# Four attention layers with expert feed-forward layers over a 16x64x512 input

A Trainium2 kernel in raw Bass, and a series of changes to it. Each change is traced through the code, then its result is given.

The kernel keeps the activation `x` in SBUF as eight tiles of 128 rows and runs four attention layers, each followed by a feed-forward layer. Weight blocks are loaded by DMA, the scalar engine copies out a high part, gpsimd subtracts it to get a low part, and the tensor engine multiplies high and low parts in three matmuls per product. In `attend` the tensor engine fills PSUM banks in the order of `lay.uses`, the scalar and vector engines empty them, and the vector engine does the softmax steps other than the exponential and adds the results to `x`. Each engine has its own program, and named semaphores order them; inside the dynamic loops `done` turns a turn and an index into a count, after `prime` has added one turn's worth in advance. `x_added` counts the additions to `x` made by the first attention layer and by the feed-forward layers.

## The inputs

The reference program's inputs, by name, type and shape:

~~~text
x: float32 [16, 64, 512]
ctx_4096: float32 [16, 64, 512]
mask_BxSxS2_ff0: float32 [16, 64, 64]
mask_1x1xSxS2_ff0: float32 [1, 1, 64, 64]
L0_xattn_Wq_w: float32 [512, 512]
L0_xattn_Wq_b: float32 [512]
L0_xattn_Wk_w: float32 [512, 512]
L0_xattn_Wk_b: float32 [512]
L0_xattn_fn_w: float32 [512]
L0_xattn_qn_w: float32 [512]
L0_xattn_kn_w: float32 [512]
L0_ffn_base_W: float32 [512, 512]
L0_ffn_gate_W: float32 [28, 512]
L0_ffn_lora_A: float32 [28, 8, 512]
L0_ffn_lora_B: float32 [28, 512, 8]
L1_xattn_wq: float32 [512, 4096]
L1_xattn_wk: float32 [512, 1024]
L1_xattn_wv: float32 [512, 1024]
L1_xattn_wo: float32 [4096, 512]
L1_ffn_weight_packed: int32 [8192, 16]
L1_ffn_weight_scale: float16 [8192, 1]
L1_ffn_weight_var_mask: bool [8192]
L1_ffn_bias: float32 [512]
L2_xattn_Wq: float32 [4096, 512]
L2_xattn_Wk: float32 [1024, 512]
L2_xattn_Wv: float32 [1024, 512]
L2_xattn_Wo: float32 [512, 4096]
L2_xattn_q_norm_w: float32 [128]
L2_xattn_k_norm_w: float32 [128]
L2_ffn_router_w: float32 [4, 512]
L2_ffn_A: float32 [4, 16, 512]
L2_ffn_B: float32 [4, 512, 16]
L3_xattn_Wq: float32 [512, 4096]
L3_xattn_Wk: float32 [512, 512]
L3_xattn_Wv: float32 [512, 512]
L3_xattn_Wo: float32 [4096, 512]
L3_ffn_W_base: float32 [512, 512]
L3_ffn_b_base: float32 [512]
L3_ffn_A_w: float32 [16, 512]
L3_ffn_B_w: float32 [512, 16]
L3_ffn_router_w: float32 [8, 512]
L3_ffn_cores: float32 [8, 16, 16]
~~~

## The kernel

This version passes the check below. Parts that the changes do not touch are left out, as marked.

~~~python
from contextlib import ExitStack
import concourse.bass as bass
import numpy as np
from concourse import mybir
F32 = mybir.dt.float32
F32R = mybir.dt.float32r
F16 = mybir.dt.float16
I32 = mybir.dt.int32
U32 = mybir.dt.uint32
U8 = mybir.dt.uint8
ALU = mybir.AluOpType
ACT = mybir.ActivationFunctionType
AX_X = mybir.AxisListType.X
P = 128
B, S, D = 16, 64, 512
ROWS = B * S
TILES = ROWS // P
KC = D // P
HALVES = 2
HALF = ROWS // HALVES
HD = 128
HEADS = 32
GH = 4
UPW = 256
NEG = -1.0e30
C_ID, C_ONE, C_BLK, C_COS, C_SIN, C_IOTA, C_END = 0, 128, 256, 384, 448, 512, 544
W_L0Q, W_L0K, W_BASE0, W_AG0, W_L1Q = 0, 1, 2, 3, 4
GROUPS = HEADS // GH
# ... lines 29 to 36 left out
W_BLOCKS = W_AG3 + 1
KV_BLOCKS = 8 + 8 + 4 + 1
class Layer:
    def __init__(self, name, subs, turns, eps, w_q, w_o, kv):
# ... lines 41 to 45 left out
        for sub in range(subs):
# ... lines 47 to 50 left out
            if sub == 0 and self.wide:
                pre = [("k", src, half) for half in range(HALVES) for src in range(2)]
                pre += [("v", 0, 0), ("v", 1, 0), q[0], ("vt", 0, 0), ("vt", 0, 1)]
                pre += [("v", 0, 1), ("v", 1, 1), q[1], ("vt", 1, 0), ("vt", 1, 1)]
                pre += [q[2], q[3], q[4]]
            elif sub == 0:
                pre = [("k", 0, 0), ("k", 0, 1), ("v", 0, 0), ("v", 0, 1)]
                pre += sq(("k", 0, 0)) + sq(("k", 0, 1))
                pre += [q[0], ("vt", 0, 0), ("vt", 1, 0), q[1]] + sq(q[0]) + [q[2]] + sq(q[1])
                pre += [q[3]] + sq(q[2]) + [q[4]] + sq(q[3])
            else:
                pre = q[0:5]
            fill = [[q[5]] + sq(q[4]), [q[6]] + sq(q[5]), [q[7]] + sq(q[6]), sq(q[7]) + [wo[0]]]
# ... lines 64 to 78 left out
    def emptier(self, use):
        if use[0] == "wo" or (self.rope and use[0] in "kq"):
            return "dve"
        return "act"
    def before(self, use):
        i = self.uses.index(use)
        for back in range(1, self.n + 1):
            if self.bank_of[(i - back) % self.n] == self.bank_of[i]:
                return self.uses[(i - back) % self.n], i - back < 0
# ... lines 88 to 90 left out
class Ffn:
    def __init__(self, name, base, bias, experts, rank, mix, scale):
        self.name, self.base, self.bias, self.experts, self.rank = name, base, bias, experts, rank
        self.mix, self.scale = mix, scale
        self.wide = experts * rank
        self.chunks = 2 if self.wide > P else 1
        self.chunk = self.wide // self.chunks if experts else 0
# ... lines 98 to 101 left out
JOB_CTX, JOB_FEAT = 0, 16
JOB_LN = [8, 24, 32, 40, 48, 56, 64, 72]
def build(nc, a, out):
    with ExitStack() as ctx:
        def sb(name, cols, dt=F32):
            return ctx.enter_context(nc.sbuf_tensor(name, [P, cols], dt))
        def sem(name):
            return ctx.enter_context(nc.semaphore(name))
        ps = [ctx.enter_context(nc.psum_tensor(f"bank{i}", [P, 512], F32)) for i in range(8)]
# ... lines 111 to 172 left out
        mT = q_sb[:, 1536:1792].rearrange("p (b r) -> p b r", b=2)
        packed = q_sb[:, 1280:2304].bitcast(I32)
        nib = q_sb[:, 2304:3328].bitcast(I32)
        nibf = tmp_sb[:, :]
        wsc = q_sb[:, 3328:4096]
        scale16 = k_sb[:, 1040:1552].bitcast(F16)
        mask_words = k_sb[:, 1552:1808].bitcast(I32)
        mask8 = mask_words.bitcast(U8)
        sc_f = v_sb[:, 512:1536]
        xn = s_sb[:, :].rearrange("p (b d) -> p b d", b=2)
        s_const = sem("consts_loaded")
        s_eps = sem("eps_written")
        s_x = sem("x_loaded")
        s_ctx = sem("ctx_loaded")
# ... lines 187 to 199 left out
        def layer_sems(lay):
            names = "full ev_act ev_dve s_full s_read s_max s_shift exp s_sum s_rec p_ready t_full pt_ready o_full o_hi o_lo"
            names += " roped" if lay.rope else ""
            names += " r_tmp r_ready normed" if lay.norm else ""
            made = {k: sem(f"{lay.name}_{k}") for k in names.split()}
            per = {k: lay.tiles for k in made}
            per.update(full=lay.n, ev_act=len(lay.by_act), ev_dve=len(lay.by_dve))
            per.update(roped=len(lay.roped), r_tmp=len(lay.normed), r_ready=len(lay.normed), normed=len(lay.normed))
            return made, per
# ... lines 209 to 212 left out
        added_before = {"L0": 0, "F0": 8, "F1": 16, "F2": 24, "F3": 32}
        def done(lay, name, turn, k):
            per = big[lay.name][1][name]
            return turn * per + (per + k)
        def prime(eng, lay, names):
            for k in names.split():
                if k in big[lay.name][0]:
                    eng.sem_inc(big[lay.name][0][k], big[lay.name][1][k])
        block = ctx.enter_context(nc.Block())
        @block.sync
        def _(sp):
            sp.dma_start(c_nat, a["ctx"]).then_inc(s_ctx, 16)
            sp.dma_start(w_raw[:, :], a["w"][0]).then_inc(w_loaded, 16)
            sp.dma_start(x, a["x"]).then_inc(s_x, 16)
            sp.dma_start(kv_raw[:, :], a["kv"][0]).then_inc(kv_loaded, 16)
            sp.dma_start(m1_sb[:, :], a["m1"]).then_inc(s_mask, 16)
            sp.dma_start(m2_sb[:, :], a["m2"]).then_inc(s_mask, 16)
            with sp.Fori(1, W_BLOCKS) as n:
                sp.wait_ge(w_split, n)
                sp.dma_start(w_raw[:, :], a["w"][bass.ds(n, 1), :, :].rearrange("a p n -> (a p) n")).then_inc(w_loaded, 16)
            for t in range(TILES):
                sp.wait_ge(x_added, added_before["F3"] + t + 1)
                sp.dma_start(out[t], x[:, t, :]).then_inc(s_out, 16)
            sp.wait_ge(s_out, 16 * TILES)
        @block.gpsimd
        def _(pool):
            pool.memset(eps5, 1e-5)
            pool.memset(eps6, 1e-6).then_inc(s_eps, 1)
            def low_w(n, dst):
                pool.wait_ge(w_hi, n + 1)
                for c in range(4):
                    cols = slice(c * 512, (c + 1) * 512)
                    last = nc.gpsimd.tensor_tensor(dst[1][:, cols], w_raw[:, cols], dst[0][:, cols].bitcast(F32), ALU.subtract)
                last.then_inc(w_split, 1)
            def low_kv(n):
                pool.wait_ge(kv_hi, n + 1)
                for c in range(2):
                    cols = slice(c * 512, (c + 1) * 512)
                    last = nc.gpsimd.tensor_tensor(kv_t[1][:, cols], kv_raw[:, cols], kv_t[0][:, cols].bitcast(F32), ALU.subtract)
                last.then_inc(kv_split, 1)
            low_w(W_L0Q, wq_t)
            low_w(W_L0K, wo_t)
            low_kv(0)
            low_w(W_BASE0, wq_t)
            low_w(W_AG0, wo_t)
            low_w(W_L1Q, wq_t)
            for lay in (L1, L2, L3):
                with pool.Fori(0, lay.turns) as g:
                    for sub in range(lay.subs):
                        n = g * (2 * lay.subs) + 2 * sub
                        low_w(n + lay.w_o, wo_t)
                        low_w(n + (lay.w_o + 1), wq_t)
                        if sub == lay.subs - 1:
                            low_kv(g + (lay.kv + 1))
                if lay is L2:
                    low_w(W_AG2, wo_t)
            low_w(W_AG3, wo_t)
        @block.scalar
        def _(act):
            steps = [0]
            def step(ins):
                steps[0] += 1
                ins.then_inc(act_step, 1)
                act.wait_ge(act_step, steps[0])
            def high_w(n, dst):
                act.wait_ge(w_loaded, n * 16 + 16)
                nc.scalar.activation(dst[0][:, :], w_raw[:, :], ACT.Copy).then_inc(w_hi, 1)
            def high_kv(n):
                act.wait_ge(kv_loaded, n * 16 + 16)
                nc.scalar.activation(kv_t[0][:, :], kv_raw[:, :], ACT.Copy).then_inc(kv_hi, 1)
            def high_turned(n, dst):
                act.wait_ge(tr_full, n + 1)
                nc.scalar.activation(dst, ps[n % 2][:, :].rearrange("p (c r) -> p c r", c=KC), ACT.Copy).then_inc(tr_hi, 1)
            def rows_of(parts_, t):
                return parts_[0][:, :, t * P:(t + 1) * P]
            def norm_x(phase):
                act.wait_ge(ln_var, phase + 1)
                nc.scalar.activation(rstd, mv[:, :, 1], ACT.Ln, bias=eps5).then_inc(ln_tmp, 1)
                act.wait_ge(ln_tmp, phase + 1)
                nc.scalar.activation(rstd, rstd, ACT.Exp, scale=-0.5).then_inc(ln_rstd, 1)
                for t in range(TILES):
                    high_turned(JOB_LN[phase] + t, rows_of(xT, t))
            nc.scalar.preload_act_table_set("natural_log_exp_and_others")
            act.dma_start(cst[:, :], a["cst"]).then_inc(s_const, 16)
            act.dma_start(qk_raw, a["qkw"]).then_inc(s_const, 16)
            for row, name in ((bq_row, "bq"), (bk_row, "bk"), (fn_row, "fn")):
                act.dma_start(row, a[name].partition_broadcast(P)).then_inc(s_const, 16)
            high_w(W_L0Q, wq_t)
            act.wait_ge(s_ctx, 16)
            for t in range(TILES):
                nc.scalar.activation(tmp_sb[:, 0:D], c_nat[:, t, :], ACT.Square, accum_out=feat_ss[:, t:t + 1]).then_inc(z["ss_c"], 1)
                act.wait_ge(z["ss_c"], t + 1)
            act.wait_ge(s_eps, 1)
# ... lines 306 to 313 left out
            def l0_p_copy(t):
                act.wait_ge(z["pt_full"], t + 1)
                if t >= 2:
                    act.wait_ge(z["av_full"], t - 1)
                nc.scalar.activation(pt_sb[:, (t % 2) * 512:(t % 2) * 512 + P], ps[6][:, P:2 * P], ACT.Copy).then_inc(z["pt_ready"], 1)
            for i in range(TILES + 3):
                if i < TILES:
                    high_turned(JOB_FEAT + i, oT[0][:, i % 4, :, :])
                if 0 <= i - 2 < TILES:
                    t = i - 2
                    act.wait_ge(z["s_read"], 3 * (t + 1))
                    nc.scalar.activation(s_sb[:, (t % 2) * 512:(t % 2) * 512 + P], s_sb[:, (t % 2) * 512:(t % 2) * 512 + P],
                                         ACT.Exp, accum_out=sm[:, t % 2, 0:1]).then_inc(z["exp"], 1)
                if i < TILES:
                    for j in range(2):
                        act.wait_ge(z["qb"], 2 * i + j + 1)
                        nc.scalar.activation(tmp_sb[:, j * D:(j + 1) * D], qk_rows[:, i % 2, j, :], ACT.Square,
                                             accum_out=ss0[:, i % 2, j:j + 1]).then_inc(z["ss"], 1)
                    act.wait_ge(z["ss"], 2 * i + 2)
                    step(nc.scalar.activation(r0[:, i % 2, :], ss0[:, i % 2, :], ACT.Ln, scale=1.0 / D, bias=eps6))
                    nc.scalar.activation(r0[:, i % 2, :], r0[:, i % 2, :], ACT.Exp, scale=-0.5).then_inc(z["r"], 1)
# ... lines 335 to 340 left out
                if 0 <= i - 2 < TILES:
                    l0_p_copy(i - 2)
            def ffn_act(f, phase):
                fs = ffn[f.name]
                for i in range(TILES + 3):
                    if i < TILES and f.experts:
                        act.wait_ge(fs["d"], i + 1)
                        if f.mix:
                            nc.scalar.activation(g1[:, 0:f.experts], g1[:, 0:f.experts], ACT.Exp, accum_out=gate_a).then_inc(fs["e"], 1)
                        else:
                            nc.scalar.activation(gate_e, gate_d, ACT.Exp).then_inc(fs["e"], 1)
# ... lines 352 to 364 left out
            def load_extra(f, n):
                if f.experts:
                    src = a[f"up{f.name}"]
                    act.dma_start(up_w[0:src.shape[0], 0:src.shape[1], :], src).then_inc(extra_loaded, 16)
                if f.mix:
                    act.dma_start(cores, a["cores"]).then_inc(extra_loaded, 16)
                if f.bias:
                    act.dma_start(bias_row, a[f"bias{f.name}"].partition_broadcast(P)).then_inc(extra_loaded, 16)
# ... lines 373 to 380 left out
            def attend(lay, phase):
# ... lines 382 to 385 left out
                with act.Fori(0, lay.turns) as g:
                    def wait(name, k):
                        act.wait_ge(own[name], done(lay, name, g, k))
                    def full(use):
                        wait("full", lay.uses.index(use) + 1)
                    def empty(use):
                        if lay.emptier(use) != "act":
                            return
                        full(use)
                        bank = ps[lay.bank_of[lay.uses.index(use)]]
                        kind = use[0]
                        if kind in "kv":
                            src, half = (use[1], use[2]) if lay.wide else (0, use[2])
                            if lay.wide:
                                inp = bank[:, :].rearrange("p (b r) -> p b r", r=S)
                                area = (k_sb if kind == "k" else vT_sb)[:, :].rearrange("p (b r) -> p b r", r=2 * S)
                                first = 8 * half if kind == "k" else 0
                                dst = area[:, first:first + 8, src * S:(src + 1) * S]
                                if kind == "v" and half == 1:
                                    full(("vt", 0, 1))
                            else:
                                inp, dst = bank[:, :], (k_sb if kind == "k" else vT_sb)[:, half * HALF:(half + 1) * HALF]
                        elif kind == "vt":
                            at = (2 * use[1] + use[2]) if lay.wide else use[1]
                            inp, dst = bank[:, :], v_sb[:, at * 512:(at + 1) * 512]
                        elif kind == "q":
                            inp, dst = bank[:, :].rearrange("p (b r) -> p b r", r=S), qT[:, 8 * use[2]:8 * use[2] + 8, use[3], :]
                        else:
                            m = lay.normed.index(use)
                            r = m1_sb[:, (m % 2) * 512:(m % 2) * 512 + 512]
                            wait("normed", m - 1)
                            nc.scalar.activation(r, bank[:, :], ACT.Ln, scale=1.0 / HD, bias=eps5).then_inc(own["ev_act"], 1)
                            wait("ev_act", lay.by_act.index(use) + 1)
                            nc.scalar.activation(r, r, ACT.Exp, scale=-0.5).then_inc(own["r_ready"], 1)
                            return
                        ins = nc.scalar.activation(dst, inp, ACT.Copy)
                        if lay.norm and kind in "kq":
                            m = lay.normed.index(("ss",) + use)
                            before = lay.normed[m - 2]
                            wait("full", lay.uses.index(before) + 1 - (lay.n if m < 2 else 0))
                            ins = nc.scalar.activation(tmp_sb[:, (m % 2) * 512:(m % 2) * 512 + 512], bank[:, :], ACT.Square)
                        ins.then_inc(own["ev_act"], 1)
                    for sub in range(lay.subs):
                        n = g * (2 * lay.subs) + 2 * sub
# ... lines 430 to 437 left out
                        for i in range(len(lay.fill[sub])):
# ... lines 439 to 441 left out
                            if 0 <= i - 1 < TILES:
# ... lines 443 to 446 left out
                                nc.scalar.activation(pt_sb[:, (t % 2) * 512:(t % 2) * 512 + w], ps[5][:, 0:w], ACT.Copy)\
                                    .then_inc(own["pt_ready"], 1)
                            if i < TILES:
                                t = sub * TILES + i
                                wait("s_shift", t + 1)
                                w = 4 * lay.keys
                                sv = s_sb[:, (t % 2) * 512:(t % 2) * 512 + w]
                                nc.scalar.activation(sv, sv, ACT.Exp, scale=scale).then_inc(own["exp"], 1)
                            if 0 <= i - 2 < TILES:
                                t = sub * TILES + i - 2
# ... lines 457 to 461 left out
                                else:
                                    wait("full", lay.uses.index(("wo", lay.subs - 1, i + 2)) + 1 - lay.n)
                                for b in range(2):
                                    ins = nc.scalar.activation(oT[0][:, t % 4, :, b * S:(b + 1) * S],
                                                               ps[6 + b][:, 0:GH * S].rearrange("p (h r) -> p h r", h=GH), ACT.Copy)
                                ins.then_inc(own["o_hi"], 1)
                            if i == 0 and sub == 0:
                                kv_next(g + (lay.kv + 1))
# ... lines 470 to 474 left out
            def kv_next(n):
                act.wait_ge(kv_split, n)
                act.dma_start(kv_raw[:, :], a["kv"][bass.ds(n, 1), :, :].rearrange("a p n -> (a p) n")).then_inc(kv_loaded, 16)
            attend(L1, 2)
            act.wait_ge(big["L1"][0]["ev_dve"], done(L1, "ev_dve", L1.turns - 1, len(L1.by_dve)))
            act.dma_start(packed, a["packed"]).then_inc(extra_loaded, 16)
            act.dma_start(scale16, a["scale16"]).then_inc(extra_loaded, 16)
            act.dma_start(mask_words, a["mask8"]).then_inc(extra_loaded, 16)
            load_extra(F1, 0)
            norm_x(3)
            for part in range(2):
                act.wait_ge(f1_w_ready, part + 1)
                for c in range(2):
                    ins = nc.scalar.activation(wo[0][:, 2 * c + part, :], nibf[:, c * D:(c + 1) * D], ACT.Copy)
                ins.then_inc(f1_w_hi, 1)
            act.wait_ge(x_added, 3 * TILES)
            attend(L2, 4)
            act.wait_ge(big["L2"][0]["ev_dve"], done(L2, "ev_dve", L2.turns - 1, len(L2.by_dve)))
            load_extra(F2, 0)
            norm_x(5)
            high_w(W_AG2, wo_t)
            ffn_act(F2, 5)
            act.wait_ge(x_added, 4 * TILES)
            attend(L3, 6)
            act.wait_ge(big["L3"][0]["ev_dve"], done(L3, "ev_dve", L3.turns - 1, len(L3.by_dve)))
            load_extra(F3, 0)
            norm_x(7)
# ... lines 502 to 504 left out
        def _(dve):
            steps = [0]
            def step(ins):
                steps[0] += 1
                ins.then_inc(dve_step, 1)
                return ins
            def settle():
                dve.wait_ge(dve_step, steps[0])
            def low_turned(n, dst):
                dve.wait_ge(tr_hi, n + 1)
                nc.vector.tensor_tensor(dst[1], ps[n % 2][:, :].rearrange("p (c r) -> p c r", c=KC), dst[0].bitcast(F32),
                                        ALU.subtract).then_inc(tr_lo, 1)
            def rows_of(parts_, t):
                return [p[:, :, t * P:(t + 1) * P] for p in parts_]
            def norm_x(phase):
                for t in range(TILES):
                    step(nc.vector.bn_stats(stats[:, 6 * t:6 * t + 6], x[:, t, :]))
                settle()
                for t in range(TILES):
                    ins = nc.vector.bn_aggr(mv[:, t, :], stats[:, 6 * t:6 * t + 6])
                ins.then_inc(ln_var, 1)
                dve.wait_ge(ln_rstd, phase + 1)
                for i in range(TILES + 1):
                    if i < TILES:
                        if i >= 2:
                            dve.wait_ge(tr_full, JOB_LN[phase] + i - 1)
                        nc.vector.tensor_scalar(xn[:, i % 2, :], x[:, i, :], mv[:, i, 0:1], rstd[:, i:i + 1],
                                                ALU.subtract, ALU.mult).then_inc(xn_ready, 1)
                    if i >= 1:
                        low_turned(JOB_LN[phase] + i - 1, rows_of(xT, i - 1))
# ... lines 535 to 545 left out
            for i in range(TILES + 4):
# ... lines 547 to 573 left out
                if 0 <= i - 3 < TILES:
                    t = i - 3
                    dve.wait_ge(z["av_full"], t + 1)
                    nc.vector.tensor_tensor(x[:, t, :], ps[7][:, :], x[:, t, :], ALU.add).then_inc(x_added, 1)
                if i < TILES:
                    dve.wait_ge(z["r"], i + 1)
# ... lines 580 to 626 left out
                settle()
                nc.vector.tensor_tensor(hm[:, t % 2, 0:e * r].rearrange("p (e r) -> p e r", e=e),
                                        lg[:, 0:r].unsqueeze(1).to_broadcast([P, e, r]),
                                        g1[:, 0:e].unsqueeze(2).to_broadcast([P, e, r]), ALU.mult).then_inc(fs["hm_ready"], 1)
            def ffn_dve(f, extra):
                fs = ffn[f.name]
                if 0 < f.experts < 8 and not f.mix:
                    step(nc.vector.memset(lg[:, f.experts:8], -3.0e38))
                for i in range(TILES + 4):
                    if i < TILES and f.experts:
                        dve.wait_ge(fs["g_full"], i + 1)
                        if i >= 2:
                            dve.wait_ge(fs["ht_full"], i - 1)
                        (gates_all if f.mix else gates_top2)(f, i, fs, ps[2 + i % 2])
                    if 0 <= i - 4 < TILES:
                        t = i - 4
                        dve.wait_ge(fs["b_full"], t + 1)
                        if f.bias:
                            dve.wait_ge(extra_loaded, extra)
                            step(nc.vector.tensor_tensor(x[:, t, :], x[:, t, :], bias_row, ALU.add))
                            settle()
                        nc.vector.tensor_tensor(x[:, t, :], ps[4 + t % 2][:, :], x[:, t, :], ALU.add).then_inc(x_added, 1)
            def attend(lay, phase):
                own, per = big[lay.name]
                prime(dve, lay, "ev_dve s_read s_max s_shift s_sum s_rec p_ready o_lo roped normed")
                dve.wait_ge(x_added, TILES * (phase // 2 + 1))
                norm_x(phase)
                if not lay.wide:
                    dve.wait_ge(s_mask, 32)
                with dve.Fori(0, lay.turns) as g:
                    def wait(name, k):
                        dve.wait_ge(own[name], done(lay, name, g, k))
                    def full(use):
                        wait("full", lay.uses.index(use) + 1)
                    def batches(ap):
                        return ap.rearrange("p (b r) -> p b r", r=S)
                    def table(c, rows):
                        return cst[rows, c:c + S].unsqueeze(1).to_broadcast([rows.stop - rows.start, HALF // S, S])
                    def rope(bank, dst, use):
                        wait("roped", lay.roped.index(use))
                        ta, tb = tmp_sb[:, 0:512], tmp_sb[:, 512:1024]
                        nc.vector.tensor_tensor(batches(ta), batches(bank[:, :]), table(C_COS, slice(0, P)), ALU.mult)
                        for lo, hi in ((0, 64), (64, 0)):
                            ins = nc.vector.tensor_tensor(batches(tb[lo:lo + 64, :]), batches(bank[hi:hi + 64, :]),
                                                          table(C_SIN, slice(hi, hi + 64)), ALU.mult)
                        ins.then_inc(own["ev_dve"], 1)
                        wait("ev_dve", lay.by_dve.index(use) + 1)
                        nc.vector.tensor_tensor(dst, batches(ta), batches(tb), ALU.add).then_inc(own["roped"], 1)
                    def empty(use):
                        kind = use[0]
                        if kind == "ss":
                            m = lay.normed.index(use)
                            wait("r_ready", m + 1)
                            r = m1_sb[:, (m % 2) * 512:(m % 2) * 512 + 512]
                            if use[1] == "k":
                                kk = k_sb[:, use[3] * HALF:(use[3] + 1) * HALF]
                                ins = nc.vector.scalar_tensor_tensor(out=kk, in0=kk, scalar=qk_w[:, 4:5], in1=r, op0=ALU.mult, op1=ALU.mult)
                            else:
                                qq = qT[:, 8 * use[3]:8 * use[3] + 8, use[4], :]
                                ins = nc.vector.tensor_tensor(qq, qq, batches(r), ALU.mult)
                            ins.then_inc(own["normed"], 1)
                            return
                        if lay.emptier(use) != "dve":
                            return
                        full(use)
                        bank = ps[lay.bank_of[lay.uses.index(use)]]
                        if kind == "k":
                            rope(bank, batches(k_sb[:, use[2] * HALF:(use[2] + 1) * HALF]), use)
                        elif kind == "q":
                            rope(bank, qT[:, 8 * use[2]:8 * use[2] + 8, use[3], :], use)
                        else:
                            t = use[2]
                            if use[1]:
                                wait("ev_dve", lay.by_dve.index(("wo", use[1] - 1, t)) + 1)
                            else:
                                wait("ev_dve", lay.by_dve.index(("wo", lay.subs - 1, t)) + 1 - len(lay.by_dve))
                            nc.vector.tensor_tensor(x[:, t, :], bank[:, :], x[:, t, :], ALU.add).then_inc(own["ev_dve"], 1)
                    for sub in range(lay.subs):
                        for use in lay.pre[sub]:
                            empty(use)
                        for i in range(len(lay.fill[sub]) + 1):
                            t = sub * TILES + i
                            w = lay.keys
                            sv = s_sb[:, (t % 2) * 512:(t % 2) * 512 + 4 * w].rearrange("p (j k) -> p j k", j=4)
                            before_scores = [u for u in lay.fill[sub][i - 1] if u[0] == "ss"] if i >= 1 else []
                            for use in before_scores:
                                empty(use)
                            if i < TILES:
                                scores = ps[3 + t % 2][:, :].rearrange("p (j k) -> p j k", j=4)[:, :, 0:w]
                                wait("s_full", t + 1)
                                wait("t_full", t - 1)
                                if lay.wide:
                                    src = scores
                                else:
                                    pair = lambda ap: ap.rearrange("p (h b) k -> p h b k", h=2)
                                    if lay.rope:
                                        m = m1_sb[:, 2 * i * S:2 * (i + 1) * S].rearrange("p (b k) -> p b k", b=2)
                                        m = m.unsqueeze(1).to_broadcast([P, 2, 2, S])
                                        nc.vector.scalar_tensor_tensor(out=pair(sv), in0=pair(scores), scalar=float(HD) ** -0.5,
                                                                       in1=m, op0=ALU.mult, op1=ALU.add).then_inc(own["s_read"], 1)
                                    else:
                                        m = m2_sb[:, :].unsqueeze(1).to_broadcast([P, 4, S])
                                        nc.vector.scalar_tensor_tensor(out=sv, in0=scores, scalar=float(HD) ** -0.5,
                                                                       in1=m, op0=ALU.mult, op1=ALU.add).then_inc(own["s_read"], 1)
                                    wait("s_read", t + 1)
                                    src = sv
                                nc.vector.tensor_reduce(mx[:, t % 2, :], src, AX_X, ALU.max).then_inc(own["s_max"], 1)
                                wait("s_max", t + 1)
                                ins = nc.vector.tensor_tensor(sv, src, mx[:, t % 2, :].unsqueeze(2).to_broadcast([P, 4, w]), ALU.subtract)
                                ins.then_inc(own["s_shift"], 1)
                            if i >= 1:
                                for use in lay.fill[sub][i - 1]:
                                    if use not in before_scores:
                                        empty(use)
                            if i < TILES:
                                wait("exp", t + 1)
                                nc.vector.tensor_reduce(sm[:, t % 2, :], sv, AX_X, ALU.add).then_inc(own["s_sum"], 1)
                                wait("s_sum", t + 1)
                                nc.vector.reciprocal(rc[:, t % 2, :], sm[:, t % 2, :]).then_inc(own["s_rec"], 1)
                                wait("s_rec", t + 1)
                                nc.vector.tensor_tensor(sv, sv, rc[:, t % 2, :].unsqueeze(2).to_broadcast([P, 4, w]), ALU.mult)\
                                    .then_inc(own["p_ready"], 1)
                            if 0 <= i - 2 < TILES:
                                u = t - 2
                                wait("o_hi", u + 1)
                                for b in range(2):
                                    cols = slice(b * S, (b + 1) * S)
                                    ins = nc.vector.tensor_tensor(oT[1][:, u % 4, :, cols],
                                                                  ps[6 + b][:, 0:GH * S].rearrange("p (h r) -> p h r", h=GH),
                                                                  oT[0][:, u % 4, :, cols].bitcast(F32), ALU.subtract)
                                ins.then_inc(own["o_lo"], 1)
                dve.wait_ge(own["ev_dve"], done(lay, "ev_dve", lay.turns - 1, len(lay.by_dve)))
            dve.wait_ge(x_added, TILES)
            norm_x(1)
            ffn_dve(F0, 0)
            attend(L1, 2)
            norm_x(3)
            dve.wait_ge(extra_loaded, 16 * (1 + 4))
            step(nc.vector.tensor_scalar(nibf, mask8, 0.5, 0.5, ALU.mult, ALU.add))
            settle()
# ... lines 767 to 791 left out
        def _(pe):
            def product(dst, lhs, rhs, first, last):
                nc.tensor.matmul(dst, lhs[0], rhs[0], start=first, stop=False)
                nc.tensor.matmul(dst, lhs[0], rhs[1], start=False, stop=False)
                return nc.tensor.matmul(dst, lhs[1], rhs[0], start=False, stop=last)
            def turn(n, src, every_second=False):
                if n >= 2:
                    pe.wait_ge(tr_lo, n - 1)
                for c in range(KC):
                    if every_second:
                        part = src[:, (c // 2) * 256:(c // 2 + 1) * 256].rearrange("p (r s) -> p s r", s=2)[:, c % 2, :]
                    else:
                        part = src[:, c * P:(c + 1) * P]
                    ins = nc.tensor.transpose(ps[n % 2][:, c * P:(c + 1) * P], part, ident)
                ins.then_inc(tr_full, 1)
            def turn_x(phase, every_second=False):
                for t in range(TILES):
                    pe.wait_ge(xn_ready, phase * TILES + t + 1)
                    turn(JOB_LN[phase] + t, xn[:, t % 2, :], every_second)
            def rows(parts_, c, t):
                return [p[:, c, t * P:(t + 1) * P] for p in parts_]
# ... lines 813 to 817 left out
            for i in range(TILES + 4):
# ... lines 819 to 845 left out
                if 0 <= i - 2 < TILES:
                    t = i - 2
                    pe.wait_ge(z["p_ready"], t + 1)
                    nc.tensor.transpose(ps[6][:, P:2 * P], s_sb[:, (t % 2) * 512:(t % 2) * 512 + P], ident).then_inc(z["pt_full"], 1)
                if 0 <= i - 3 < TILES:
                    t = i - 3
                    pe.wait_ge(z["pt_ready"], t + 1)
                    if t >= 1:
                        pe.wait_ge(x_added, t)
                    nc.tensor.matmul(ps[7][:, :], pt_sb[:, (t % 2) * 512:(t % 2) * 512 + P], c_nat[:, t, :], start=True, stop=True)\
                        .then_inc(z["av_full"], 1)
# ... lines 857 to 865 left out
            def ffn_pe(f, phase, w_need, extra):
                fs = ffn[f.name]
                turn_x(phase, f is F1)
                pe.wait_ge(tr_lo, JOB_LN[phase] + TILES)
                base_w = wo if f is F1 else wq
                for i in range(TILES + 4):
# ... lines 872 to 886 left out
                    if 0 <= i - 2 < TILES and f.mix:
                        t = i - 2
                        pe.wait_ge(extra_loaded, extra)
                        pe.wait_ge(fs["ht_ready"], t + 1)
                        if t >= 1:
                            pe.wait_ge(fs["mx_ready"], t)
                        nc.tensor.matmul(ps[7][0:16, 0:P], cores, hT[:, t % 4, 0, :], start=True, stop=True).then_inc(fs["mx_full"], 1)
                    if 0 <= i - 3 < TILES:
                        t = i - 3
                        if t >= 2:
                            pe.wait_ge(x_added, added_before[f.name] + t - 1)
                        bank = ps[4 + t % 2][:, :]
                        if f is F1:
# ... lines 900 to 903 left out
                        if f.experts:
                            pe.wait_ge(extra_loaded, extra)
                            if f.mix:
                                pe.wait_ge(fs["mx_ready"], t + 1)
                                ins = nc.tensor.matmul(bank, mT[0:16, t % 2, :], up_w[0:16, 0, :], start=False, stop=True)
                            else:
                                pe.wait_ge(fs["ht_ready"], t + 1)
                                for c in range(f.chunks):
                                    ins = nc.tensor.matmul(bank, hT[0:f.chunk, t % 4, c, :], up_w[0:f.chunk, c, :],
                                                           start=(not f.base and c == 0), stop=(c == f.chunks - 1))
                        ins.then_inc(fs["b_full"], 1)
            def attend(lay, phase):
                own, per = big[lay.name]
                prime(pe, lay, "full s_full t_full o_full")
                turn_x(phase)
                pe.wait_ge(tr_lo, JOB_LN[phase] + TILES)
                with pe.Fori(0, lay.turns) as g:
                    def wait(name, k):
                        pe.wait_ge(own[name], done(lay, name, g, k))
                    def emptied(use, turns_ago=0):
                        who = lay.emptier(use)
                        these = lay.by_act if who == "act" else lay.by_dve
                        wait(f"ev_{who}", these.index(use) + 1 - turns_ago * len(these))
                    def usable(use):
                        if lay.rope:
                            wait("roped", lay.roped.index(use) + 1)
                        elif lay.norm:
                            wait("normed", lay.normed.index(("ss",) + use) + 1)
                        else:
                            emptied(use)
                    def dense(use):
# ... lines 935 to 938 left out
                        if kind in "kv":
                            src = xT if lay.wide and use[1] == 1 else cT
                            half = use[2]
                            if use == lay.uses[0]:
                                pe.wait_ge(kv_split, g + (lay.kv + 1))
                            for c in range(KC):
                                ins = product(bank[:, :], [p[:, "kv".index(kind), c, :] for p in wkv],
# ... lines 946 to 967 left out
                        else:
                            _, sub, t = use
                            if t == 0:
                                n = g * (2 * lay.subs) + 2 * sub
                                pe.wait_ge(w_split, n + (lay.w_o + 1))
                            wait("o_lo", sub * TILES + t + 1)
                            for h in range(GH):
# ... lines 975 to 1038 left out
def kernel(**inputs):
# ... lines 1040 to 1042 left out
    def tiles(m):
        return np.ascontiguousarray(m.reshape(TILES, P, D).transpose(1, 0, 2))
    def by_input(m):
        wide = np.zeros((D, D), m.dtype)
        wide[:, :m.shape[1]] = m
        return wide.reshape(KC, P, D).transpose(1, 0, 2).reshape(P, KC * D)
    def by_head(m):
        return m.reshape(GH, HD, D).transpose(1, 0, 2).reshape(P, GH * D)
# ... lines 1051 to 1092 left out
    arrays = {
# ... lines 1094 to 1100 left out
        "bk": f["L0_xattn_Wk_b"],
        "fn": f["L0_xattn_fn_w"],
        "m1": np.concatenate([m1, m1]),
        "m2": np.concatenate([m2, m2]),
        "packed": packed.transpose(1, 0, 2).reshape(P, 2 * D),
        "scale16": over(f["L1_ffn_weight_scale"]),
        "mask8": np.ascontiguousarray(over(f["L1_ffn_weight_var_mask"].view(np.uint8))).view(np.int32),
        "biasF1": f["L1_ffn_bias"],
        "biasF3": f["L3_ffn_b_base"],
        "upF0": f["L0_ffn_lora_B"].transpose(0, 2, 1).reshape(2, 112, D).transpose(1, 0, 2),
        "upF2": f["L2_ffn_B"].transpose(0, 2, 1).reshape(64, 1, D),
        "upF3": f["L3_ffn_B_w"].T.reshape(16, 1, D),
        "cores": f["L3_ffn_cores"].reshape(128, 16),
# ... lines 1114 to 1116 left out
    aps = {k: nc.dram_tensor(f"in_{k}", v.shape, mybir.dt.from_np(v.dtype), kind="ExternalInput").ap()
           for k, v in arrays.items()}
    out = nc.dram_tensor("out_x", (TILES, P, D), F32, kind="ExternalOutput").ap()
# ... lines 1120 to 1123 left out
~~~

## The check

Each version is built for the chip and then run in the instruction-level simulator with its race detector on. The run must end, and the outputs must be finite and agree with the reference within bounds. A version can fail by a data race (a PSUM bank conflict among them), a semaphore race, a deadlock, NaN or inf, wrong values, a read of memory that it has not written, or a refusal by the build. The simulator fills memory that was never written with NaN and refuses most reads of bytes that still belong to an earlier tile.

## Change 1, to the kernel above

~~~diff
--- before.py
+++ after.py
@@ -176,8 +176,7 @@
         nibf = tmp_sb[:, :]
         wsc = q_sb[:, 3328:4096]
         scale16 = k_sb[:, 1040:1552].bitcast(F16)
-        mask_words = k_sb[:, 1552:1808].bitcast(I32)
-        mask8 = mask_words.bitcast(U8)
+        mask8 = k_sb[:, 1552:1808].bitcast(U8)
         sc_f = v_sb[:, 512:1536]
         xn = s_sb[:, :].rearrange("p (b d) -> p b d", b=2)
         s_const = sem("consts_loaded")
@@ -237,6 +236,7 @@
         @block.gpsimd
         def _(pool):
             pool.memset(eps5, 1e-5)
+            pool.memset(lg, -3.0e38)
             pool.memset(eps6, 1e-6).then_inc(s_eps, 1)
             def low_w(n, dst):
                 pool.wait_ge(w_hi, n + 1)
@@ -292,7 +292,6 @@
                 nc.scalar.activation(rstd, rstd, ACT.Exp, scale=-0.5).then_inc(ln_rstd, 1)
                 for t in range(TILES):
                     high_turned(JOB_LN[phase] + t, rows_of(xT, t))
-            nc.scalar.preload_act_table_set("natural_log_exp_and_others")
             act.dma_start(cst[:, :], a["cst"]).then_inc(s_const, 16)
             act.dma_start(qk_raw, a["qkw"]).then_inc(s_const, 16)
             for row, name in ((bq_row, "bq"), (bk_row, "bk"), (fn_row, "fn")):
@@ -479,7 +478,7 @@
             act.wait_ge(big["L1"][0]["ev_dve"], done(L1, "ev_dve", L1.turns - 1, len(L1.by_dve)))
             act.dma_start(packed, a["packed"]).then_inc(extra_loaded, 16)
             act.dma_start(scale16, a["scale16"]).then_inc(extra_loaded, 16)
-            act.dma_start(mask_words, a["mask8"]).then_inc(extra_loaded, 16)
+            act.dma_start(mask8, a["mask8"]).then_inc(extra_loaded, 16)
             load_extra(F1, 0)
             norm_x(3)
             for part in range(2):
@@ -630,8 +629,7 @@
                                         g1[:, 0:e].unsqueeze(2).to_broadcast([P, e, r]), ALU.mult).then_inc(fs["hm_ready"], 1)
             def ffn_dve(f, extra):
                 fs = ffn[f.name]
-                if 0 < f.experts < 8 and not f.mix:
-                    step(nc.vector.memset(lg[:, f.experts:8], -3.0e38))
+                base = added_before[f.name]
                 for i in range(TILES + 4):
                     if i < TILES and f.experts:
                         dve.wait_ge(fs["g_full"], i + 1)
@@ -649,7 +647,7 @@
             def attend(lay, phase):
                 own, per = big[lay.name]
                 prime(dve, lay, "ev_dve s_read s_max s_shift s_sum s_rec p_ready o_lo roped normed")
-                dve.wait_ge(x_added, TILES * (phase // 2 + 1))
+                dve.wait_ge(x_added, added_before["L0"] + TILES * (phase // 2))
                 norm_x(phase)
                 if not lay.wide:
                     dve.wait_ge(s_mask, 32)
@@ -708,9 +706,6 @@
                             t = sub * TILES + i
                             w = lay.keys
                             sv = s_sb[:, (t % 2) * 512:(t % 2) * 512 + 4 * w].rearrange("p (j k) -> p j k", j=4)
-                            before_scores = [u for u in lay.fill[sub][i - 1] if u[0] == "ss"] if i >= 1 else []
-                            for use in before_scores:
-                                empty(use)
                             if i < TILES:
                                 scores = ps[3 + t % 2][:, :].rearrange("p (j k) -> p j k", j=4)[:, :, 0:w]
                                 wait("s_full", t + 1)
@@ -736,8 +731,7 @@
                                 ins.then_inc(own["s_shift"], 1)
                             if i >= 1:
                                 for use in lay.fill[sub][i - 1]:
-                                    if use not in before_scores:
-                                        empty(use)
+                                    empty(use)
                             if i < TILES:
                                 wait("exp", t + 1)
                                 nc.vector.tensor_reduce(sm[:, t % 2, :], sv, AX_X, ALU.add).then_inc(own["s_sum"], 1)
@@ -1104,7 +1098,7 @@
         "m2": np.concatenate([m2, m2]),
         "packed": packed.transpose(1, 0, 2).reshape(P, 2 * D),
         "scale16": over(f["L1_ffn_weight_scale"]),
-        "mask8": np.ascontiguousarray(over(f["L1_ffn_weight_var_mask"].view(np.uint8))).view(np.int32),
+        "mask8": over(f["L1_ffn_weight_var_mask"].view(np.uint8)),
         "biasF1": f["L1_ffn_bias"],
         "biasF3": f["L3_ffn_b_base"],
         "upF0": f["L0_ffn_lora_B"].transpose(0, 2, 1).reshape(2, 112, D).transpose(1, 0, 2),
~~~

The change loads `mask8` as bytes, drops the activation-table preload, fills `lg` once from gpsimd, rewrites the vector engine's `x_added` wait in `attend`, and empties every `ss` use in `fill` after the score steps. Two things are to be checked: whether no score that `s_full` announces needs a `normed` count posted only later in that iteration, and whether `norm_x` starts after the preceding FFN's additions to `x` have completed.

`fill[3]` is `sq(q[7]) + [wo[0]]`, and the vector engine empties it at i = 4, posting the `normed` of `q[7]`. `pre` squares `q[0]` to `q[3]` ahead of tile 0, so `q[4]` to `q[7]` make up the half of `qT` that tile 4 needs. The kernel posts that count before `wait("s_full", t + 1)`, the change behind it. In a `lay.norm` layer, where `usable` waits for `normed`, score and count wait for each other. That fault lies inside `dve.Fori`, after `norm_x`.

`x_added` reaches 8 with L0 and 16 with F0. At phase 2 the old wait is 8 * (1 + 1) = 16. The new one is 0 + 8 * 1 = 8, met before `ffn_dve(F0, 0)` starts. The tensor engine's product for t = 7 waits for `added_before[f.name] + t - 1`, which is six F0 additions, and `b_full` passes that on. Nothing covers the last two. By the Trainium skill's VectorE page the drain does not make a same-engine read after write safe, so `bn_stats` reads those tiles of `x` unordered, ahead of any score.

Verdict: it fails with a data race.

Result: the version failed with a data race.

~~~text
RaceCondition: Single-core race (core 0)
READ(x_sb) without proper synchronization with prior op WRITE(x_sb) which is DVE instruction #289, but this READ is only synchronized with DVE instructions through #288.
Prior Instruction I-2214 : DVE TensorTensor wait:S[F0_b_full]>=7 out=[dt.float32@x_sb_set+3072:[[4096, 128], [1, 512]]] in=[dt.float32@bank4_set:[[512, 128], [1, 512]], dt.float32@x_sb_set+3072:[[4096, 128], [1, 512]]] op=AluOpType.add  update:S[x_added]++1
Current Instruction I-2233 : DVE BNStats out=[dt.float32@stats_set+36:[[48, 128], [1, 6]]] in=[dt.float32@x_sb_set+3072:[[4096, 128], [1, 512]]]  update:S[dve_step]++1
~~~

## Change 2, to the kernel above

~~~diff
--- before.py
+++ after.py
@@ -54,7 +54,7 @@
                 pre += [("v", 0, 1), ("v", 1, 1), q[1], ("vt", 1, 0), ("vt", 1, 1)]
                 pre += [q[2], q[3], q[4]]
             elif sub == 0:
-                pre = [("k", 0, 0), ("k", 0, 1), ("v", 0, 0), ("v", 0, 1)]
+                pre = [("k", 0, 0), ("v", 0, 0), ("k", 0, 1), ("v", 0, 1)]
                 pre += sq(("k", 0, 0)) + sq(("k", 0, 1))
                 pre += [q[0], ("vt", 0, 0), ("vt", 1, 0), q[1]] + sq(q[0]) + [q[2]] + sq(q[1])
                 pre += [q[3]] + sq(q[2]) + [q[4]] + sq(q[3])
@@ -218,6 +218,13 @@
             for k in names.split():
                 if k in big[lay.name][0]:
                     eng.sem_inc(big[lay.name][0][k], big[lay.name][1][k])
+        def batches(ap):
+            return ap.rearrange("p (b r) -> p b r", r=S)
+        rope_terms = [[area[:, ROWS + i * HALF:ROWS + (i + 1) * HALF] for i in range(2)] for area in (k_sb, v_sb)]
+        def place_of(use):
+            if use[0] == "k":
+                return batches(k_sb[:, use[2] * HALF:(use[2] + 1) * HALF])
+            return qT[:, 8 * use[2]:8 * use[2] + 8, use[3], :]
         block = ctx.enter_context(nc.Block())
         @block.sync
         def _(sp):
@@ -256,10 +263,26 @@
             low_w(W_BASE0, wq_t)
             low_w(W_AG0, wo_t)
             low_w(W_L1Q, wq_t)
+            def rope_sums(lay, g, uses):
+                own = big[lay.name][0]
+                for use in uses:
+                    if use not in lay.roped:
+                        continue
+                    pool.wait_ge(own["ev_dve"], done(lay, "ev_dve", g, lay.by_dve.index(use) + 1))
+                    ta, tb = rope_terms[lay.roped.index(use) % 2]
+                    nc.gpsimd.tensor_tensor(place_of(use), batches(ta), batches(tb), ALU.add).then_inc(own["roped"], 1)
             for lay in (L1, L2, L3):
+                prime(pool, lay, "roped")
                 with pool.Fori(0, lay.turns) as g:
                     for sub in range(lay.subs):
                         n = g * (2 * lay.subs) + 2 * sub
+                        if lay.rope:
+                            rope_sums(lay, g, lay.pre[sub][:5])
+                            low_w(n + lay.w_o, wo_t)
+                            rope_sums(lay, g, lay.pre[sub][5:] + [u for fill in lay.fill[sub] for u in fill])
+                            low_w(n + (lay.w_o + 1), wq_t)
+                            low_kv(g + (lay.kv + 1))
+                            continue
                         low_w(n + lay.w_o, wo_t)
                         low_w(n + (lay.w_o + 1), wq_t)
                         if sub == lay.subs - 1:
@@ -658,20 +681,17 @@
                         dve.wait_ge(own[name], done(lay, name, g, k))
                     def full(use):
                         wait("full", lay.uses.index(use) + 1)
-                    def batches(ap):
-                        return ap.rearrange("p (b r) -> p b r", r=S)
                     def table(c, rows):
                         return cst[rows, c:c + S].unsqueeze(1).to_broadcast([rows.stop - rows.start, HALF // S, S])
-                    def rope(bank, dst, use):
-                        wait("roped", lay.roped.index(use))
-                        ta, tb = tmp_sb[:, 0:512], tmp_sb[:, 512:1024]
+                    def rope(bank, use):
+                        m = lay.roped.index(use)
+                        wait("roped", m - 1)
+                        ta, tb = rope_terms[m % 2]
                         nc.vector.tensor_tensor(batches(ta), batches(bank[:, :]), table(C_COS, slice(0, P)), ALU.mult)
                         for lo, hi in ((0, 64), (64, 0)):
                             ins = nc.vector.tensor_tensor(batches(tb[lo:lo + 64, :]), batches(bank[hi:hi + 64, :]),
                                                           table(C_SIN, slice(hi, hi + 64)), ALU.mult)
                         ins.then_inc(own["ev_dve"], 1)
-                        wait("ev_dve", lay.by_dve.index(use) + 1)
-                        nc.vector.tensor_tensor(dst, batches(ta), batches(tb), ALU.add).then_inc(own["roped"], 1)
                     def empty(use):
                         kind = use[0]
                         if kind == "ss":
@@ -690,10 +710,8 @@
                             return
                         full(use)
                         bank = ps[lay.bank_of[lay.uses.index(use)]]
-                        if kind == "k":
-                            rope(bank, batches(k_sb[:, use[2] * HALF:(use[2] + 1) * HALF]), use)
-                        elif kind == "q":
-                            rope(bank, qT[:, 8 * use[2]:8 * use[2] + 8, use[3], :], use)
+                        if kind in "kq":
+                            rope(bank, use)
                         else:
                             t = use[2]
                             if use[1]:
~~~

The change moves the final rope addition from the vector engine to gpsimd, holds its terms in `k_sb` and `v_sb`, and interleaves `k` and `v` in `pre`. Two things are to be checked: whether the increments of `roped`, priming included, match the counts its waiters compute with `done`, and whether each `rope_terms` pair is rewritten only after gpsimd has read it.

`prime` adds `per` to a semaphore, and `done` returns `turn * per + (per + k)`, which allows for one priming. The vector engine still has `roped` in its `prime` list, and the diff adds `prime(pool, lay, "roped")`. After both, `roped` stands at 2 * per before gpsimd has made a single sum. Each sum adds 1, so every waiter is let through `per` sums early, the tensor engine in `usable` included.

`rope` writes the pair `rope_terms[m % 2]` after `wait("roped", m - 1)`. Uses 0 and 2 share the pair in `k_sb`. In turn 0, use 2 waits for per + 1, which is meant to say that sum 0 is complete; 2 * per satisfies it with no sum made. `rope_sums` waits for `ev_dve` before it reads `ta` and `tb`. That orders the read behind the vector engine's writes for use 0, but holds nothing back for use 2. The vector engine can therefore write its cosine product for use 2 into `ta` while gpsimd is still reading those columns for the first `k` half, a write over an unfinished read.

Verdict: it fails with a data race.

Result: the version failed with a data race.

~~~text
RaceCondition: Single-core race (core 0)
WRITE(k_sb) without proper synchronization with prior op READ(k_sb) which is Pool instruction #30, but this WRITE is only synchronized with Pool instructions through #29.
Prior Instruction I-131 :  PL TensorTensor wait:S[L1_ev_dve]>=R[Pool_tmp_128] out=[dt.float32@k_sb_set:[[2048, 128], [1, 512]]] in=[dt.float32@k_sb_set+1024:[[2048, 128], [1, 512]], dt.float32@k_sb_set+1536:[[2048, 128], [1, 512]]] op=AluOpType.add  update:S[L1_roped]++1
Current Instruction I-2352 : DVE TensorTensor wait:S[L1_roped]>=R[DVE_tmp_2349] out=[dt.float32@k_sb_set+1024:[[2048, 128], [1, 512]]] in=[dt.float32@bank1_set:[[512, 128], [1, 512]], dt.float32@cst_set+384:[[544, 128], [0, 8], [1, 64]]] op=AluOpType.mult 
~~~

## Change 3, to the kernel above

This one passes the check and is taken as given; a later change starts from it.

~~~diff
--- before.py
+++ after.py
@@ -218,6 +218,13 @@
             for k in names.split():
                 if k in big[lay.name][0]:
                     eng.sem_inc(big[lay.name][0][k], big[lay.name][1][k])
+        def batches(ap):
+            return ap.rearrange("p (b r) -> p b r", r=S)
+        rope_terms = [[area[:, ROWS + i * HALF:ROWS + (i + 1) * HALF] for i in range(2)] for area in (k_sb, v_sb)]
+        def place_of(use):
+            if use[0] == "k":
+                return batches(k_sb[:, use[2] * HALF:(use[2] + 1) * HALF])
+            return qT[:, 8 * use[2]:8 * use[2] + 8, use[3], :]
         block = ctx.enter_context(nc.Block())
         @block.sync
         def _(sp):
~~~

## Change 4, on top of change 3

This one passes the check and is taken as given; later changes start from it.

~~~diff
--- before.py
+++ after.py
@@ -54,7 +54,7 @@
                 pre += [("v", 0, 1), ("v", 1, 1), q[1], ("vt", 1, 0), ("vt", 1, 1)]
                 pre += [q[2], q[3], q[4]]
             elif sub == 0:
-                pre = [("k", 0, 0), ("k", 0, 1), ("v", 0, 0), ("v", 0, 1)]
+                pre = [("k", 0, 0), ("v", 0, 0), ("k", 0, 1), ("v", 0, 1)]
                 pre += sq(("k", 0, 0)) + sq(("k", 0, 1))
                 pre += [q[0], ("vt", 0, 0), ("vt", 1, 0), q[1]] + sq(q[0]) + [q[2]] + sq(q[1])
                 pre += [q[3]] + sq(q[2]) + [q[4]] + sq(q[3])
@@ -263,10 +263,26 @@
             low_w(W_BASE0, wq_t)
             low_w(W_AG0, wo_t)
             low_w(W_L1Q, wq_t)
+            def rope_sums(lay, g, uses):
+                own = big[lay.name][0]
+                for use in uses:
+                    if use not in lay.roped:
+                        continue
+                    pool.wait_ge(own["ev_dve"], done(lay, "ev_dve", g, lay.by_dve.index(use) + 1))
+                    ta, tb = rope_terms[lay.roped.index(use) % 2]
+                    nc.gpsimd.tensor_tensor(place_of(use), batches(ta), batches(tb), ALU.add).then_inc(own["roped"], 1)
             for lay in (L1, L2, L3):
+                prime(pool, lay, "roped")
                 with pool.Fori(0, lay.turns) as g:
                     for sub in range(lay.subs):
                         n = g * (2 * lay.subs) + 2 * sub
+                        if lay.rope:
+                            rope_sums(lay, g, lay.pre[sub][:5])
+                            low_w(n + lay.w_o, wo_t)
+                            rope_sums(lay, g, lay.pre[sub][5:] + [u for fill in lay.fill[sub] for u in fill])
+                            low_w(n + (lay.w_o + 1), wq_t)
+                            low_kv(g + (lay.kv + 1))
+                            continue
                         low_w(n + lay.w_o, wo_t)
                         low_w(n + (lay.w_o + 1), wq_t)
                         if sub == lay.subs - 1:
@@ -655,7 +671,7 @@
                         nc.vector.tensor_tensor(x[:, t, :], ps[4 + t % 2][:, :], x[:, t, :], ALU.add).then_inc(x_added, 1)
             def attend(lay, phase):
                 own, per = big[lay.name]
-                prime(dve, lay, "ev_dve s_read s_max s_shift s_sum s_rec p_ready o_lo roped normed")
+                prime(dve, lay, "ev_dve s_read s_max s_shift s_sum s_rec p_ready o_lo normed")
                 dve.wait_ge(x_added, TILES * (phase // 2 + 1))
                 norm_x(phase)
                 if not lay.wide:
@@ -665,20 +681,17 @@
                         dve.wait_ge(own[name], done(lay, name, g, k))
                     def full(use):
                         wait("full", lay.uses.index(use) + 1)
-                    def batches(ap):
-                        return ap.rearrange("p (b r) -> p b r", r=S)
                     def table(c, rows):
                         return cst[rows, c:c + S].unsqueeze(1).to_broadcast([rows.stop - rows.start, HALF // S, S])
-                    def rope(bank, dst, use):
-                        wait("roped", lay.roped.index(use))
-                        ta, tb = tmp_sb[:, 0:512], tmp_sb[:, 512:1024]
+                    def rope(bank, use):
+                        m = lay.roped.index(use)
+                        wait("roped", m - 1)
+                        ta, tb = rope_terms[m % 2]
                         nc.vector.tensor_tensor(batches(ta), batches(bank[:, :]), table(C_COS, slice(0, P)), ALU.mult)
                         for lo, hi in ((0, 64), (64, 0)):
                             ins = nc.vector.tensor_tensor(batches(tb[lo:lo + 64, :]), batches(bank[hi:hi + 64, :]),
                                                           table(C_SIN, slice(hi, hi + 64)), ALU.mult)
                         ins.then_inc(own["ev_dve"], 1)
-                        wait("ev_dve", lay.by_dve.index(use) + 1)
-                        nc.vector.tensor_tensor(dst, batches(ta), batches(tb), ALU.add).then_inc(own["roped"], 1)
                     def empty(use):
                         kind = use[0]
                         if kind == "ss":
@@ -697,10 +710,8 @@
                             return
                         full(use)
                         bank = ps[lay.bank_of[lay.uses.index(use)]]
-                        if kind == "k":
-                            rope(bank, batches(k_sb[:, use[2] * HALF:(use[2] + 1) * HALF]), use)
-                        elif kind == "q":
-                            rope(bank, qT[:, 8 * use[2]:8 * use[2] + 8, use[3], :], use)
+                        if kind in "kq":
+                            rope(bank, use)
                         else:
                             t = use[2]
                             if use[1]:
~~~

## Change 5, on top of change 4

~~~diff
--- before.py
+++ after.py
@@ -54,7 +54,7 @@
                 pre += [("v", 0, 1), ("v", 1, 1), q[1], ("vt", 1, 0), ("vt", 1, 1)]
                 pre += [q[2], q[3], q[4]]
             elif sub == 0:
-                pre = [("k", 0, 0), ("v", 0, 0), ("k", 0, 1), ("v", 0, 1)]
+                pre = [("k", 0, 0), ("k", 0, 1), ("v", 0, 0), ("v", 0, 1)]
                 pre += sq(("k", 0, 0)) + sq(("k", 0, 1))
                 pre += [q[0], ("vt", 0, 0), ("vt", 1, 0), q[1]] + sq(q[0]) + [q[2]] + sq(q[1])
                 pre += [q[3]] + sq(q[2]) + [q[4]] + sq(q[3])
~~~

The change puts both `k` uses ahead of both `v` uses again in the first `pre` list of the layers that are not wide. Two things are to be checked: whether each PSUM bank is still emptied by the use that `before` names ahead of its refill, and whether `rope_sums` and `rope` still take the `k` uses in the order of `ev_dve`, `roped` and `rope_terms`.

`before` walks back from a use's place in `uses` to the nearest one on the same bank, and `emptied` turns that use into a count of `ev_act` or `ev_dve`, so both follow the list. Only `("k", 0, 1)` and `("v", 0, 0)` trade places. In the rope layer the vector engine empties the first, posting `ev_dve` on the last of three products that read the bank. It waits for `full` and for `roped` at m - 1 = 0, which priming or the previous turn's sums meet. The scalar engine empties the second after `full`. With `lay.norm` the scalar engine empties both, and the `full` wait on `lay.normed[m - 2]` for m < 2 reaches back one turn. Neither emptying needs a later use, so each refill finds its bank released.

The swap leaves `("k", 0, 0)` ahead of `("k", 0, 1)`, so they keep `roped` indices 0 and 1 and their pairs in `k_sb` and `v_sb`. `lay.pre[sub][:5]` holds the same five uses, so gpsimd makes the same sums in the same order ahead of `low_w`. Use m rewrites its pair after sum m - 2, that pair's last reader.

Verdict: it passes the check.

Result: the version passed the check.
